# A change to a kernel

A Trainium2 kernel in raw Bass. Each change is traced through the code before it is run; then its result is given, and at the end why.

## The inputs

From the reference program:

~~~python
kernel_name = 'mk_dlrm_tower_d1_rec_r8_a5f555'
~~~

The reference program's inputs, by name, type and shape:

~~~text
dense_ctx: float32 [2048, 16]
ids: int32 [2048, 32]
tbl_0: float32 [1000, 64]
tbl_1: float32 [125000, 64]
tbl_2: float32 [1250, 64]
tbl_3: float32 [12500, 64]
tbl_4: float32 [12500, 64]
tbl_5: float32 [1250, 64]
tbl_6: float32 [1000, 64]
tbl_7: float32 [1000, 64]
tbl_8: float32 [12500, 64]
tbl_9: float32 [12500, 64]
tbl_10: float32 [125000, 64]
tbl_11: float32 [12500, 64]
tbl_12: float32 [125000, 64]
tbl_13: float32 [12500, 64]
tbl_14: float32 [1250, 64]
tbl_15: float32 [1000, 64]
tbl_16: float32 [1250, 64]
tbl_17: float32 [1250, 64]
tbl_18: float32 [12500, 64]
tbl_19: float32 [1000, 64]
tbl_20: float32 [12500, 64]
tbl_21: float32 [1000, 64]
tbl_22: float32 [1000, 64]
tbl_23: float32 [1000, 64]
tbl_24: float32 [1000, 64]
tbl_25: float32 [1000, 64]
tbl_26: float32 [1250, 64]
tbl_27: float32 [1250, 64]
tbl_28: float32 [1000, 64]
tbl_29: float32 [1000, 64]
tbl_30: float32 [1000, 64]
tbl_31: float32 [1000, 64]
W_top1: float32 [544, 512]
b_top1: float32 [512]
W_top2: float32 [512, 256]
b_top2: float32 [256]
W_top3: float32 [256, 1]
L0_rec_kernels: float32 [496, 64, 64]
~~~

## The kernel

This version passes the check below.

~~~python
import concourse.bass as bass
from concourse import mybir
from contextlib import ExitStack, nullcontext
P = 128
BATCH, FIELDS, DIM = 2048, 32, 64
DENSE = 16
N1, N2 = 512, 256
COUPLES = FIELDS // 2
TILE = 512
TILES = BATCH // TILE
ROWSETS = TILE // P
GATHER_SLOTS = 4
Y_SLOTS = 2
X_BANKS = 3
PROD_SLOTS = 4
QUADS = 4
STACK_SLOTS = 4
UNITS_PER_CHUNK = 64
RAW_CHUNKS = 16
RAW_SLOTS = 4
RAW_EARLY = 8
RAW_LATE_SLOTS = 2
def interaction_units():
    units = []
    for i in range(FIELDS - 2, -1, -1):
        couples = list(range((i + 1) // 2 if i % 2 else i // 2, COUPLES))
        if i % 2 == 0:
            couples.reverse()
        units += [(i, m) for m in couples]
    for j in range(0, len(units), 2):
        if units[j][1] > units[j + 1][1]:
            units[j], units[j + 1] = units[j + 1], units[j]
    return units
def single(unit):
    return unit[0] == 2 * unit[1]
UNITS = interaction_units()
PAIRS = FIELDS * (FIELDS - 1) // 2
BLOCKS = 2 * len(UNITS)
CHUNKS = len(UNITS) // UNITS_PER_CHUNK
RAW_BLOCKS = BLOCKS // RAW_CHUNKS
def last_product(wanted):
    return max(u // 2 for u, unit in enumerate(UNITS) if wanted(*unit))
def last_of_step(i):
    return last_product(lambda a, _: a == i)
def last_of_couple(m):
    return last_product(lambda _, b: b == m)
def first_of_step(i):
    return min(u for u, unit in enumerate(UNITS) if unit[0] == i) // 2
N_PROD = len(UNITS) // 2
N_GROUPS = N_PROD // 2
GROUPS_PER_CHUNK = UNITS_PER_CHUNK // QUADS
FIELDS_AT = first_of_step(0)
AHEAD = 6
assert N_PROD % Y_SLOTS == 0 and N_PROD % PROD_SLOTS == 0 and (FIELDS + 1) % X_BANKS == 0
def plan():
    lows = {0: [FIELDS - STACK_SLOTS, FIELDS - STACK_SLOTS - 1]}
    def low_after(j, latest):
        return max(j, min(j + 1 + j % 2, latest))
    order = [("high", FIELDS - STACK_SLOTS), ("high", FIELDS - STACK_SLOTS - 1)]
    group = 0
    for j in range(N_PROD):
        if j == FIELDS_AT:
            order.append(("fields",))
        order.append(("product", j))
        if j % 2 == 0 and j // 2 < RAW_CHUNKS - RAW_EARLY:
            order.append(("split k", RAW_EARLY + j // 2))
        if j == FIELDS_AT + 1:
            order.append(("read fields",))
        order += [("low", f) for f in lows.pop(j, ())]
        for i in range(FIELDS - 2, 0, -1):
            if last_of_step(i) == j:
                f = i - STACK_SLOTS
                if f >= 0:
                    order.append(("high", f))
                    lows.setdefault(low_after(j, first_of_step(f) - 1), []).append(f)
                if 0 <= f - 1 < FIELDS - AHEAD:
                    order.append(("transpose", f - 1))
        if j % 2 == 1 and j >= 3:
            order.append(("sum", group))
            group += 1
        for n, step in enumerate((1, 2, 3, 4, 6)):
            if j == FIELDS_AT + step:
                order.append(("transpose", 2 * FIELDS - 1 - n))
                if n < STACK_SLOTS - 1:
                    order.append(("high", 2 * FIELDS - 1 - n))
                    lows.setdefault(low_after(j, N_PROD - 1), []).append(2 * FIELDS - 1 - n)
    order.append(("sum", group))
    order.append(("transpose", 2 * FIELDS - AHEAD))
    assert not lows
    return order
ORDER = plan()
def z_row(u):
    c, r = divmod(u, UNITS_PER_CHUNK)
    s, q = divmod(r, QUADS)
    return c, 32 * q + 2 * s
def field_row(f):
    s, q = divmod(f // 2, QUADS)
    return 32 * q + 2 * s + f % 2
DENSE_ROW = 2 * (COUPLES // QUADS)
EVACS = [*range(CHUNKS - 1), CHUNKS, CHUNKS - 1]
N_EVACS = len(EVACS)
J1, J2 = N1 // P, N2 // P
MLP_STEPS = [(layer, b, j) for layer, n in ((1, J1), (2, J2), (3, 1)) for b in range(2) for j in range(n)]
MLP = len(MLP_STEPS)
MLP_PASSES = TILES // 2
def mlp_at(layer, b, j):
    return MLP_STEPS.index((layer, b, j))
def tower_program(nc, dense_t, ids, tables, pair_k, w1, b1, w2, b2, w3, sums, out):
    f32, f32r, i32 = mybir.dt.float32, mybir.dt.float32r, mybir.dt.int32
    ACT = mybir.ActivationFunctionType
    ALU = mybir.AluOpType
    with ExitStack() as ctx:
        def sb(name, shape, dt):
            return ctx.enter_context(nc.sbuf_tensor(name, shape, dt))
        def bank(name, shape):
            return ctx.enter_context(nc.psum_tensor(name, shape, f32))
        def sem(name):
            return ctx.enter_context(nc.semaphore(name))
        k_split = sb("k_split", [P, BLOCKS, DIM], f32r)
        x_hi = sb("x_hi", [P, STACK_SLOTS, TILE], f32r)
        x_lo = sb("x_lo", [P, STACK_SLOTS, TILE], f32r)
        xt = sb("xt", [P, COUPLES, TILE], f32)
        prod = sb("prod", [P, PROD_SLOTS, 2 * TILE], f32)
        rows = sb("rows", [P, GATHER_SLOTS, ROWSETS, 2, DIM], f32)
        twice = sb("twice", [P, 2, ROWSETS, 2, DIM], f32)
        sums_sb = sb("sums_sb", [P, TILE], f32)
        ids_now = sb("ids_now", [P, ROWSETS * FIELDS], i32)
        ones_strip = sb("ones_strip", [P, 62], f32)
        ident = sb("ident", [P, P], f32)
        b1_sb = sb("b1_sb", [P, J1], f32)
        b2_sb = sb("b2_sb", [P, J2], f32)
        w3_sb = sb("w3_sb", [P, J2], f32)
        xt_flat = xt[:, :, :].rearrange("p m b -> p (m b)")
        raw_cols = RAW_BLOCKS * DIM
        raw = [xt_flat[0:DIM, r * raw_cols:(r + 1) * raw_cols].rearrange("p (k e) -> p k e", e=DIM)
               for r in range(RAW_SLOTS)]
        prod_flat = prod[:, :, :].rearrange("p s b -> p (s b)").rearrange("p (s b) -> p s b", b=TILE)
        rows_flat = rows[:, :, :, :, :].rearrange("p s c h d -> p (s c h d)").rearrange(
            "p (s b) -> p s b", b=TILE)
        w1_sb = xt[:, COUPLES - CHUNKS - 1:COUPLES, :]
        w2_sb = twice[:, :, :, :, :].rearrange("p h c a d -> p (h c a d)").rearrange("p (k n) -> p k n", k=J1)
        h_in_first = COUPLES - 2 * (CHUNKS + 1)
        h_in = [xt[:, h_in_first:h_in_first + CHUNKS + 1, :], prod_flat[:, 0:CHUNKS + 1, :]]
        h1 = [xt[:, J2:J2 + J1, :], rows_flat]
        h2 = [xt[:, 0:J2, :], prod_flat[:, CHUNKS + 1:CHUNKS + 1 + J2, :]]
        y_sb = [prod_flat[0:1, CHUNKS + 1 + J2, :], sums_sb[0:1, :]]
        y_banks = [bank(f"y{i}", [P, 2, TILE]) for i in range(Y_SLOTS)]
        acc = bank("acc", [P, TILE])
        x_banks = [bank(f"x{i}", [P, TILE]) for i in range(X_BANKS)]
        mlp_bank = [y_banks[b // 2][:, b % 2, :] for b in range(2 * Y_SLOTS)] + \
            [x[:] for x in x_banks] + [acc[:]]
        ids_loaded = sem("ids_loaded")
        ident_zeroed = sem("ident_zeroed")
        strip_zeroed = sem("strip_zeroed")
        consts_made = sem("consts_made")
        raw_loaded = [sem(f"raw_loaded{r}") for r in range(RAW_SLOTS)]
        k_high = sem("k_high")
        k_ready = sem("k_ready")
        pool_passed = sem("pool_passed")
        act_passed = sem("act_passed")
        gathered = [sem(f"gathered{s}") for s in range(GATHER_SLOTS)]
        doubled = sem("doubled")
        transposed = sem("transposed")
        xt_copied = sem("xt_copied")
        high_made = sem("high_made")
        x_free = sem("x_free")
        y_full = sem("y_full")
        y_free = sem("y_free")
        summed = sem("summed")
        fields_summed = sem("fields_summed")
        acc_read = sem("acc_read")
        stored = sem("stored")
        small_loaded = sem("small_loaded")
        weights_loaded = sem("weights_loaded")
        h_loaded = [sem(f"h_loaded{b}") for b in range(2)]
        mlp_done = sem("mlp_done")
        mlp_read = sem("mlp_read")
        out_stored = [sem(f"out_stored{b}") for b in range(2)]
        block = ctx.enter_context(nc.Block())
        def before(t, n):
            return (t + 1) * n
        ROWS_IN = COUPLES // GATHER_SLOTS * ROWSETS * 2 * 16
        def raw_slot(r):
            if r < RAW_EARLY:
                return r % RAW_SLOTS, r // RAW_SLOTS
            s = (r - RAW_EARLY) % RAW_LATE_SLOTS
            return s, RAW_EARLY // RAW_SLOTS + (r - RAW_EARLY) // RAW_LATE_SLOTS
        def nth(f):
            return FIELDS - 1 - f
        X_USES = FIELDS + 1
        def in_tile(t, f):
            return (t, f) if f < FIELDS else (t + 1, f - FIELDS)
        def guard(engine, t, f):
            return engine.If(t < TILES - 1) if f >= FIELDS else nullcontext()
        @block.gpsimd
        def _(pool):
            pool.memset(ident[:], 0.0).then_inc(ident_zeroed, 1)
            pool.wait_ge(ident_zeroed, 1)
            pool.affine_select(out=ident[:], in_=ident[:], compare_op=ALU.not_equal, fill=1.0, base=0,
                               pattern=[[-1, P]], channel_multiplier=1).then_inc(consts_made, 1)
            with pool.Fori(0, TILES) as t:
                pool.dma_start(ids_now[:], ids[:, bass.ds(t, 1), :].rearrange("p o n -> p (o n)")
                               ).then_inc(ids_loaded, 16)
                pool.wait_ge(ids_loaded, 16 * (t + 1))
                pool.sem_inc(pool_passed, 1)
                for k in range(COUPLES):
                    m, s = COUPLES - 1 - k, k % GATHER_SLOTS
                    pool.wait_ge(doubled, before(t, FIELDS) + 2 * (k - GATHER_SLOTS) + 2)
                    pool.sem_inc(pool_passed, 1)
                    for h in (1, 0):
                        for c in range(ROWSETS):
                            f = 2 * m + h
                            pool.indirect_dma_start(
                                out=rows[:, s, c, h, :], out_offset=None, in_=tables[f],
                                in_offset=bass.IndirectOffsetOnAxis(
                                    ap=ids_now[:, c * FIELDS + f:c * FIELDS + f + 1], axis=0)
                            ).then_inc(gathered[s], 16)
                for s in range(GATHER_SLOTS):
                    pool.wait_ge(gathered[s], before(t, ROWS_IN))
                    pool.sem_inc(pool_passed, 1)
        @block.sync
        def _(sp):
            for r in range(RAW_CHUNKS):
                s, used = raw_slot(r)
                if used:
                    sp.wait_ge(k_ready, max(q for q in range(r) if raw_slot(q)[0] == s) + 1)
                sp.dma_start(raw[s],
                             pair_k[:, r * raw_cols:(r + 1) * raw_cols].rearrange("p (k e) -> p k e", e=DIM)
                             ).then_inc(raw_loaded[s], 16)
            sp.dma_start(b1_sb[:], b1).then_inc(small_loaded, 16)
            sp.dma_start(b2_sb[:], b2).then_inc(small_loaded, 16)
            sp.dma_start(w3_sb[:], w3).then_inc(small_loaded, 16)
            def store_sums(t, n):
                if EVACS[n] == CHUNKS:
                    sp.wait_ge(x_free, X_USES * (t + 1))
                else:
                    sp.wait_ge(acc_read, before(t, CHUNKS) + EVACS[n] + 1)
                sp.dma_start(sums[EVACS[n], :, bass.ds(t * TILE, TILE)], sums_sb[:]).then_inc(stored, 16)
            with sp.Fori(0, TILES - 1) as t:
                for n in range(N_EVACS):
                    store_sums(t, n)
            t = TILES - 1
            for n in range(N_EVACS - 1):
                store_sums(t, n)
            sp.wait_ge(transposed, TILES * FIELDS)
            sp.dma_start(w2_sb, w2).then_inc(weights_loaded, 16)
            sp.wait_ge(y_free, before(t, N_PROD) + last_of_couple(COUPLES - CHUNKS - 1) + 1)
            sp.dma_start(w1_sb, w1).then_inc(weights_loaded, 16)
            def load_h(n, b):
                cols = bass.ds(n * TILE, TILE)
                lo, hi = DENSE_ROW, DENSE_ROW + DENSE
                sp.dma_start(h_in[b][:, 0:CHUNKS, :], sums[0:CHUNKS, :, cols].rearrange("c p b -> p c b")
                             ).then_inc(h_loaded[b], 16)
                sp.dma_start(h_in[b][0:lo, CHUNKS, :], sums[CHUNKS, 0:lo, cols]).then_inc(h_loaded[b], 16)
                sp.dma_start(h_in[b][lo:hi, CHUNKS, :], dense_t[:, cols]).then_inc(h_loaded[b], 16)
                sp.dma_start(h_in[b][hi:P, CHUNKS, :], sums[CHUNKS, hi:P, cols]).then_inc(h_loaded[b], 16)
            sp.wait_ge(y_free, before(t, N_PROD) + last_of_couple(h_in_first) + 1)
            sp.wait_ge(stored, 16 * (N_EVACS + 1))
            load_h(0, 0)
            store_sums(t, N_EVACS - 1)
            sp.wait_ge(summed, before(t, N_GROUPS) + N_GROUPS)
            sp.wait_ge(stored, 16 * (TILES * N_EVACS + 1))
            load_h(1, 1)
            with sp.Fori(1, MLP_PASSES) as i:
                for b in range(2):
                    sp.wait_ge(mlp_done, i * MLP + mlp_at(1, b, J1 - 1) + 1)
                    load_h(2 * i + b, b)
        @block.scalar
        def _(act):
            act.sem_inc(acc_read, CHUNKS)
            act.sem_inc(stored, 16)
            act.sem_inc(doubled, FIELDS)
            act.sem_inc(mlp_read, MLP)
            for b in range(2):
                act.sem_inc(out_stored[b], 16)
            def double(t, f):
                k, s = nth(f) // 2, nth(f) // 2 % GATHER_SLOTS
                act.wait_ge(gathered[s], ROWS_IN * t + (k // GATHER_SLOTS + 1) * (ROWSETS * 32))
                nc.scalar.copy(twice[:, f % 2, :, :, :],
                               rows[:, s, :, f % 2:f % 2 + 1, :].to_broadcast([P, ROWSETS, 2, DIM])
                               ).then_inc(doubled, 1)
            def copy_field(t, f):
                act.wait_ge(transposed, FIELDS * t + nth(f) + 1)
                act.wait_ge(y_free, before(t, N_PROD) - N_PROD + last_of_couple(f // 2) + 1)
                part = slice(DIM * (f % 2), DIM * (f % 2) + DIM)
                nc.scalar.copy(xt[part, f // 2, :], x_banks[nth(f) % X_BANKS][part, :]).then_inc(xt_copied, 1)
            def make_high(t, f):
                if f == FIELDS - 1 - STACK_SLOTS:
                    act.wait_ge(x_free, X_USES * t + 1)
                elif f < FIELDS - STACK_SLOTS:
                    act.wait_ge(y_full, before(t, N_PROD) + last_of_step(f + STACK_SLOTS) + 1)
                else:
                    act.wait_ge(y_full, before(t, N_PROD) - N_PROD
                                + last_of_step(f + STACK_SLOTS - FIELDS) + 1)
                nc.scalar.copy(x_hi[:, f % STACK_SLOTS, :], x_banks[nth(f) % X_BANKS][:]
                               ).then_inc(high_made, 1)
            def k_high_part(r):
                s, used = raw_slot(r)
                act.wait_ge(raw_loaded[s], 16 * (used + 1))
                nc.scalar.copy(k_split[0:DIM, r * RAW_BLOCKS:(r + 1) * RAW_BLOCKS, :], raw[s]
                               ).then_inc(k_high, 1)
            for r in range(RAW_EARLY):
                k_high_part(r)
            double(0, FIELDS - 1)
            double(0, FIELDS - 2)
            act.wait_ge(k_ready, RAW_EARLY)
            for f in range(FIELDS - 1, FIELDS - 1 - AHEAD, -1):
                copy_field(0, f)
                double(0, f - 2)
                if f > FIELDS - STACK_SLOTS:
                    make_high(0, f)
            with act.Fori(0, TILES) as t:
                for what in ORDER:
                    if what[0] == "transpose":
                        f = what[1]
                        with guard(act, t, f):
                            copy_field(*in_tile(t, f))
                        with guard(act, t, f if f >= 2 else FIELDS):
                            double(*in_tile(t, f - 2 if f >= 2 else f - 2 + 2 * FIELDS))
                    elif what[0] == "split k":
                        with act.If(t < 1):
                            k_high_part(what[1])
                            if what[1] == RAW_CHUNKS - 1:
                                act.wait_ge(k_ready, RAW_CHUNKS)
                                act.sem_inc(act_passed, 1)
                    elif what[0] == "high":
                        with guard(act, t, what[1]):
                            make_high(*in_tile(t, what[1]))
                    elif what[0] == "sum" and what[1] % GROUPS_PER_CHUNK == GROUPS_PER_CHUNK - 1:
                        act.wait_ge(summed, before(t, N_GROUPS) + what[1] + 1)
                        n = EVACS.index(what[1] // GROUPS_PER_CHUNK)
                        act.wait_ge(stored, 16 * (t * N_EVACS + n + 1))
                        nc.scalar.copy(sums_sb[:], acc[:]).then_inc(acc_read, 1)
            act.wait_ge(y_free, before(TILES - 1, N_PROD) + N_PROD)
            act.wait_ge(summed, before(TILES - 1, N_GROUPS) + N_GROUPS)
            act.wait_ge(stored, 16 * (TILES * N_EVACS + 1))
            act.wait_ge(small_loaded, 48)
            with act.Fori(0, MLP_PASSES) as i:
                for n, (layer, b, j) in enumerate(MLP_STEPS):
                    act.wait_ge(mlp_done, before(i, MLP) + n + 1)
                    src = mlp_bank[n % 8]
                    if layer == 1:
                        nc.scalar.activation(h1[b][:, j, :], src, ACT.Relu, bias=b1_sb[:, j:j + 1]
                                             ).then_inc(mlp_read, 1)
                    elif layer == 2:
                        nc.scalar.activation(h2[b][:, j, :], src, ACT.Relu, bias=b2_sb[:, j:j + 1]
                                             ).then_inc(mlp_read, 1)
                    else:
                        act.wait_ge(out_stored[b], 16 * (i + 1))
                        nc.scalar.copy(y_sb[b], src[0:1, :]).then_inc(mlp_read, 1)
                        act.wait_ge(mlp_read, before(i, MLP) + n + 1)
                        act.dma_start(out[0:1, bass.ds((2 * i + b) * TILE, TILE)], y_sb[b]
                                      ).then_inc(out_stored[b], 16)
            for b in range(2):
                act.wait_ge(out_stored[b], 16 * (MLP_PASSES + 1))
        @block.vector
        def _(dve):
            dve.memset(ones_strip[:], 0.0).then_inc(strip_zeroed, 1)
            dve.wait_ge(strip_zeroed, 1)
            dve.memset(ones_strip[0:DIM, 30:31], 1.0).then_inc(consts_made, 1)
            dve.memset(ones_strip[DIM:P, 31:32], 1.0).then_inc(consts_made, 1)
            dve.sem_inc(y_free, N_PROD)
            def k_low_part(r):
                blocks = slice(r * RAW_BLOCKS, (r + 1) * RAW_BLOCKS)
                dve.wait_ge(k_high, r + 1)
                nc.vector.tensor_tensor(k_split[DIM:P, blocks, :], raw[raw_slot(r)[0]],
                                        k_split[0:DIM, blocks, :], ALU.subtract).then_inc(k_ready, 1)
            for r in range(RAW_EARLY):
                k_low_part(r)
            def make_low(t, f):
                x = x_banks[nth(f) % X_BANKS]
                dve.wait_ge(xt_copied, FIELDS * t + nth(f) + 1)
                dve.wait_ge(high_made, FIELDS * t + nth(f) + 1)
                nc.vector.tensor_tensor(x_lo[:, f % STACK_SLOTS, :], x[:], x_hi[:, f % STACK_SLOTS, :],
                                        ALU.subtract).then_inc(x_free, 1)
            def multiply(t, j):
                dve.wait_ge(y_full, before(t, N_PROD) + j + 1)
                dve.wait_ge(summed, before(t, N_GROUPS) + (j - PROD_SLOTS) // 2 + 1)
                m0, m1 = UNITS[2 * j][1], UNITS[2 * j + 1][1]
                x = xt[:, m0:m0 + 2, :] if m1 > m0 else xt[:, m0:m0 + 1, :].to_broadcast([P, 2, TILE])
                nc.vector.tensor_tensor(prod[:, j % PROD_SLOTS, :].rearrange("p (a b) -> p a b", a=2),
                                        y_banks[j % Y_SLOTS][:, :, :], x, ALU.mult).then_inc(y_free, 1)
            def read_fields(t):
                dve.wait_ge(fields_summed, t + 1)
                dve.wait_ge(stored, 16 * (t * N_EVACS + CHUNKS))
                nc.vector.tensor_copy(sums_sb[:], x_banks[FIELDS % X_BANKS][:]).then_inc(x_free, 1)
            for f in range(FIELDS - 1, FIELDS - STACK_SLOTS, -1):
                make_low(0, f)
            with dve.Fori(0, TILES) as t:
                for what in ORDER:
                    if what[0] == "product":
                        multiply(t, what[1])
                    elif what[0] == "read fields":
                        read_fields(t)
                    elif what[0] == "split k":
                        with dve.If(t < 1):
                            k_low_part(what[1])
                    elif what[0] == "low":
                        with guard(dve, t, what[1]):
                            make_low(*in_tile(t, what[1]))
        @block.tensor
        def _(pe):
            pe.sem_inc(y_full, N_PROD)
            pe.sem_inc(summed, N_GROUPS)
            pe.sem_inc(mlp_done, MLP)
            pe.wait_ge(consts_made, 3)
            def transpose_field(t, f):
                pe.wait_ge(doubled, before(t, FIELDS) + nth(f) + 1)
                if not isinstance(t, int) or nth(f) >= X_BANKS:
                    pe.wait_ge(x_free, X_USES * t + nth(f) - X_BANKS + 1)
                for c in range(ROWSETS):
                    last = nc.tensor.transpose(x_banks[nth(f) % X_BANKS][:, P * c:P * c + P],
                                               twice[:, f % 2, c, :, :].rearrange("p a d -> p (a d)"), ident[:])
                last.then_inc(transposed, 1)
            def multiply_units(t, j):
                y = y_banks[j % Y_SLOTS]
                pe.wait_ge(y_free, before(t, N_PROD) + j - Y_SLOTS + 1)
                for a in range(2):
                    u = 2 * j + a
                    i = UNITS[u][0]
                    if j == first_of_step(i):
                        pe.wait_ge(x_free, X_USES * t + nth(i) + 1)
                    if 2 * u % RAW_BLOCKS == 0:
                        pe.wait_ge(k_ready, 2 * u // RAW_BLOCKS + 1)
                    k_unit = k_split[:, 2 * u:2 * u + 2, :].rearrange("p a e -> p (a e)")
                    for x, first in ((x_hi, True), (x_lo, False)):
                        last = nc.tensor.matmul(y[:, a, :], k_unit, x[:, i % STACK_SLOTS, :],
                                                start=first, stop=not first)
                last.then_inc(y_full, 1)
            def sum_group(t, g):
                c, s = divmod(g, GROUPS_PER_CHUNK)
                if s == 0:
                    pe.wait_ge(acc_read, before(t, CHUNKS) + c)
                pe.wait_ge(y_free, before(t, N_PROD) + 2 * g + 2)
                for q in range(QUADS):
                    last = nc.tensor.matmul(
                        acc[32 * q:32 * q + 32, :], ones_strip[:, 30 - 2 * s:62 - 2 * s],
                        prod[:, (2 * g + q // 2) % PROD_SLOTS, (q % 2) * TILE:(q % 2 + 1) * TILE],
                        start=s == 0, stop=s == GROUPS_PER_CHUNK - 1)
                last.then_inc(summed, 1)
            def sum_fields(t):
                pe.wait_ge(x_free, X_USES * t + nth(0) + 1)
                for s in range(COUPLES // QUADS):
                    for q in range(QUADS):
                        last = nc.tensor.matmul(x_banks[FIELDS % X_BANKS][32 * q:32 * q + 32, :],
                                                ones_strip[:, 30 - 2 * s:62 - 2 * s],
                                                xt[:, QUADS * s + q, :],
                                                start=s == 0, stop=s == COUPLES // QUADS - 1)
                last.then_inc(fields_summed, 1)
            for f in range(FIELDS - 1, FIELDS - 1 - AHEAD, -1):
                transpose_field(0, f)
            with pe.Fori(0, TILES) as t:
                for what in ORDER:
                    if what[0] == "transpose":
                        with guard(pe, t, what[1]):
                            transpose_field(*in_tile(t, what[1]))
                    elif what[0] == "product":
                        multiply_units(t, what[1])
                    elif what[0] == "sum":
                        sum_group(t, what[1])
                    elif what[0] == "fields":
                        sum_fields(t)
            pe.wait_ge(y_free, before(TILES - 1, N_PROD) + N_PROD)
            pe.wait_ge(weights_loaded, 32)
            pe.wait_ge(small_loaded, 48)
            with pe.Fori(0, MLP_PASSES) as i:
                for n, (layer, b, j) in enumerate(MLP_STEPS):
                    if layer == 1 and j == 0:
                        pe.wait_ge(h_loaded[b], 64 * (i + 1))
                    elif layer == 2 and j == 0:
                        pe.wait_ge(mlp_read, before(i, MLP) + mlp_at(1, b, J1 - 1) + 1)
                    elif layer == 3:
                        pe.wait_ge(mlp_read, before(i, MLP) + mlp_at(2, b, J2 - 1) + 1)
                    if n == 7:
                        pe.wait_ge(acc_read, before(TILES - 1, CHUNKS) + CHUNKS)
                    held = n - 8 if n >= 8 else max(x for x in range(MLP) if x % 8 == n) - MLP
                    pe.wait_ge(mlp_read, before(i, MLP) + held + 1)
                    w, x, k = ((w1_sb, h_in, CHUNKS + 1), (w2_sb, h1, J1), (None, h2, J2))[layer - 1]
                    dst = mlp_bank[n % 8] if layer < 3 else mlp_bank[n % 8][0:1, :]
                    for c in range(k):
                        lhs = w3_sb[:, c:c + 1] if layer == 3 else w[:, c, j * P:(j + 1) * P]
                        last = nc.tensor.matmul(dst, lhs, x[b][:, c, :], start=c == 0, stop=c == k - 1)
                    last.then_inc(mlp_done, 1)
def kernel(**inputs):
    import numpy as np
    import concourse.bacc as bacc
    from concourse.bass_utils import run_bass_kernel_spmd
    f32 = mybir.dt.float32
    nc = bacc.Bacc("TRN2", target_bir_lowering=False, num_devices=1)
    arrays = {}
    def dram_in(name, a):
        a = np.ascontiguousarray(a)
        arrays[name] = a
        return nc.dram_tensor(name, a.shape, mybir.dt.from_np(a.dtype), kind="ExternalInput").ap()
    ids = np.asarray(inputs["ids"]).reshape(TILES, ROWSETS, P, FIELDS).transpose(2, 0, 1, 3)
    ids = ids.reshape(P, TILES, ROWSETS * FIELDS)
    index = {}
    for i in range(FIELDS):
        for j in range(i + 1, FIELDS):
            index[(i, j)] = len(index)
    pair_k = np.asarray(inputs["L0_rec_kernels"])
    k = np.zeros((DIM, BLOCKS, DIM), pair_k.dtype)
    w_top1 = np.asarray(inputs["W_top1"])
    w1 = np.zeros((CHUNKS + 1, P, N1), w_top1.dtype)
    for u, (i, m) in enumerate(UNITS):
        c, row = z_row(u)
        for h in ((1,) if single((i, m)) else (0, 1)):
            k[:, 2 * u + h] = pair_k[index[(i, 2 * m + h)]]
            w1[c, row + h] = w_top1[FIELDS + index[(i, 2 * m + h)]]
    for f in range(FIELDS):
        w1[CHUNKS, field_row(f)] = w_top1[f]
    w1[CHUNKS, DENSE_ROW:DENSE_ROW + DENSE] = w_top1[FIELDS + PAIRS:]
    args = [
        dram_in("dense_t", np.asarray(inputs["dense_ctx"]).T),
        dram_in("ids", ids),
        [dram_in(f"tbl_{f}", np.asarray(inputs[f"tbl_{f}"])) for f in range(FIELDS)],
        dram_in("pair_k", k.reshape(DIM, BLOCKS * DIM)),
        dram_in("w1", w1.transpose(1, 0, 2)),
        dram_in("b1", np.asarray(inputs["b_top1"]).reshape(J1, P).T),
        dram_in("w2", np.asarray(inputs["W_top2"]).reshape(J1, P, N2).transpose(1, 0, 2)),
        dram_in("b2", np.asarray(inputs["b_top2"]).reshape(J2, P).T),
        dram_in("w3", np.asarray(inputs["W_top3"]).reshape(J2, P).T),
        nc.dram_tensor("sums", (CHUNKS + 1, P, BATCH), f32).ap(),
        nc.dram_tensor("out", (1, BATCH), f32, kind="ExternalOutput").ap(),
    ]
    tower_program(nc, *args)
    r = run_bass_kernel_spmd(nc, [arrays], core_ids=[0])
    return r.results[0]["out"].reshape(BATCH, 1)
~~~

## The check

Each version is built for the chip and then run in the instruction-level simulator with its race detector on. The run must end, and the outputs must be finite and agree with the reference within bounds. A version can fail by a data race, a semaphore race, a deadlock, NaN or inf, wrong values, a read of memory that it has not written, or a refusal by the build. The simulator fills memory that was never written with NaN and refuses most reads of bytes that still belong to an earlier tile.

## Change 1, to the kernel above

~~~diff
--- before.py
+++ after.py
@@ -6,6 +6,7 @@
 DENSE = 16
 N1, N2 = 512, 256
 COUPLES = FIELDS // 2
+FIELD_QUADS = FIELDS // 4
 TILE = 512
 TILES = BATCH // TILE
 ROWSETS = TILE // P
@@ -22,30 +23,45 @@
 RAW_LATE_SLOTS = 2
 def interaction_units():
     units = []
-    for i in range(FIELDS - 2, -1, -1):
-        couples = list(range((i + 1) // 2 if i % 2 else i // 2, COUPLES))
-        if i % 2 == 0:
-            couples.reverse()
-        units += [(i, m) for m in couples]
+    for quad in range(FIELD_QUADS - 1, -1, -1):
+        a, b, c, d = range(4 * quad, 4 * quad + 4)
+        above = range(COUPLES - 1, 2 * quad + 1, -1)
+        units += [(i, m) for i in (d, c, b) for m in above]
+        units += [(b, COUPLES), (c, COUPLES + 1)]
+        units += [(a, m) for m in (*above, 2 * quad + 1)]
     for j in range(0, len(units), 2):
         if units[j][1] > units[j + 1][1]:
             units[j], units[j + 1] = units[j + 1], units[j]
     return units
-def single(unit):
-    return unit[0] == 2 * unit[1]
+def couple_fields(i, m):
+    first = 4 * (i // 4)
+    if m == COUPLES:
+        return first, first + 3
+    if m == COUPLES + 1:
+        return first + 1, first + 3
+    return 2 * m, 2 * m + 1
 UNITS = interaction_units()
 PAIRS = FIELDS * (FIELDS - 1) // 2
 BLOCKS = 2 * len(UNITS)
-CHUNKS = len(UNITS) // UNITS_PER_CHUNK
+CHUNKS = -(-len(UNITS) // UNITS_PER_CHUNK)
 RAW_BLOCKS = BLOCKS // RAW_CHUNKS
 def last_product(wanted):
     return max(u // 2 for u, unit in enumerate(UNITS) if wanted(*unit))
 def last_of_step(i):
     return last_product(lambda a, _: a == i)
 def last_of_couple(m):
-    return last_product(lambda _, b: b == m)
+    return last_product(lambda a, b: b == m or b >= COUPLES and a // 4 == m // 2)
+def last_of_quad(quad):
+    return last_product(lambda a, b: a // 4 == quad and b >= COUPLES)
 def first_of_step(i):
     return min(u for u, unit in enumerate(UNITS) if unit[0] == i) // 2
+def stack_slot(f):
+    return STACK_SLOTS - 1 if f == 0 else (FIELDS - 2 - f) % STACK_SLOTS
+def slot_before(f):
+    g = f + 1
+    while g % FIELDS == FIELDS - 1 or stack_slot(g % FIELDS) != stack_slot(f):
+        g += 1
+    return g if g < FIELDS else g - 2 * FIELDS
 N_PROD = len(UNITS) // 2
 N_GROUPS = N_PROD // 2
 GROUPS_PER_CHUNK = UNITS_PER_CHUNK // QUADS
@@ -53,10 +69,11 @@
 AHEAD = 6
 assert N_PROD % Y_SLOTS == 0 and N_PROD % PROD_SLOTS == 0 and (FIELDS + 1) % X_BANKS == 0
 def plan():
-    lows = {0: [FIELDS - STACK_SLOTS, FIELDS - STACK_SLOTS - 1]}
+    first = FIELDS - 1 - STACK_SLOTS
+    lows = {0: [first]}
     def low_after(j, latest):
         return max(j, min(j + 1 + j % 2, latest))
-    order = [("high", FIELDS - STACK_SLOTS), ("high", FIELDS - STACK_SLOTS - 1)]
+    order = [("high", first)]
     group = 0
     for j in range(N_PROD):
         if j == FIELDS_AT:
@@ -68,22 +85,27 @@
             order.append(("read fields",))
         order += [("low", f) for f in lows.pop(j, ())]
         for i in range(FIELDS - 2, 0, -1):
-            if last_of_step(i) == j:
-                f = i - STACK_SLOTS
-                if f >= 0:
-                    order.append(("high", f))
-                    lows.setdefault(low_after(j, first_of_step(f) - 1), []).append(f)
-                if 0 <= f - 1 < FIELDS - AHEAD:
-                    order.append(("transpose", f - 1))
+            if max(map(last_of_step, range(i, FIELDS - 1))) == j:
+                for f in range(first - 1, -1, -1):
+                    if slot_before(f) == i:
+                        order.append(("high", f))
+                        lows.setdefault(low_after(j, first_of_step(f) - 1), []).append(f)
+                if i - 5 >= 0:
+                    order.append(("transpose", i - 5))
+                if i % 4 == 3:
+                    order.append(("extra", i // 4))
         if j % 2 == 1 and j >= 3:
             order.append(("sum", group))
             group += 1
         for n, step in enumerate((1, 2, 3, 4, 6)):
             if j == FIELDS_AT + step:
-                order.append(("transpose", 2 * FIELDS - 1 - n))
-                if n < STACK_SLOTS - 1:
-                    order.append(("high", 2 * FIELDS - 1 - n))
-                    lows.setdefault(low_after(j, N_PROD - 1), []).append(2 * FIELDS - 1 - n)
+                f = 2 * FIELDS - 1 - n
+                order.append(("transpose", f))
+                if 1 <= n < STACK_SLOTS:
+                    order.append(("high", f))
+                    lows.setdefault(low_after(j, N_PROD - 1), []).append(f)
+                if n == 3:
+                    order.append(("extra", 2 * FIELD_QUADS - 1))
     order.append(("sum", group))
     order.append(("transpose", 2 * FIELDS - AHEAD))
     assert not lows
@@ -96,6 +118,8 @@
 def field_row(f):
     s, q = divmod(f // 2, QUADS)
     return 32 * q + 2 * s + f % 2
+def ends_chunk(g):
+    return g % GROUPS_PER_CHUNK == GROUPS_PER_CHUNK - 1 or g == N_GROUPS - 1
 DENSE_ROW = 2 * (COUPLES // QUADS)
 EVACS = [*range(CHUNKS - 1), CHUNKS, CHUNKS - 1]
 N_EVACS = len(EVACS)
@@ -119,7 +143,7 @@
         k_split = sb("k_split", [P, BLOCKS, DIM], f32r)
         x_hi = sb("x_hi", [P, STACK_SLOTS, TILE], f32r)
         x_lo = sb("x_lo", [P, STACK_SLOTS, TILE], f32r)
-        xt = sb("xt", [P, COUPLES, TILE], f32)
+        xt = sb("xt", [P, COUPLES + 2, TILE], f32)
         prod = sb("prod", [P, PROD_SLOTS, 2 * TILE], f32)
         rows = sb("rows", [P, GATHER_SLOTS, ROWSETS, 2, DIM], f32)
         twice = sb("twice", [P, 2, ROWSETS, 2, DIM], f32)
@@ -163,6 +187,7 @@
         transposed = sem("transposed")
         xt_copied = sem("xt_copied")
         high_made = sem("high_made")
+        extra_made = sem("extra_made")
         x_free = sem("x_free")
         y_full = sem("y_full")
         y_free = sem("y_free")
@@ -187,7 +212,9 @@
             return s, RAW_EARLY // RAW_SLOTS + (r - RAW_EARLY) // RAW_LATE_SLOTS
         def nth(f):
             return FIELDS - 1 - f
-        X_USES = FIELDS + 1
+        X_USES = FIELDS
+        def freed(t, f):
+            return X_USES * t + nth(f)
         def in_tile(t, f):
             return (t, f) if f < FIELDS else (t + 1, f - FIELDS)
         def guard(engine, t, f):
@@ -285,15 +312,20 @@
                 part = slice(DIM * (f % 2), DIM * (f % 2) + DIM)
                 nc.scalar.copy(xt[part, f // 2, :], x_banks[nth(f) % X_BANKS][part, :]).then_inc(xt_copied, 1)
             def make_high(t, f):
-                if f == FIELDS - 1 - STACK_SLOTS:
-                    act.wait_ge(x_free, X_USES * t + 1)
-                elif f < FIELDS - STACK_SLOTS:
-                    act.wait_ge(y_full, before(t, N_PROD) + last_of_step(f + STACK_SLOTS) + 1)
-                else:
-                    act.wait_ge(y_full, before(t, N_PROD) - N_PROD
-                                + last_of_step(f + STACK_SLOTS - FIELDS) + 1)
-                nc.scalar.copy(x_hi[:, f % STACK_SLOTS, :], x_banks[nth(f) % X_BANKS][:]
+                g = slot_before(f)
+                act.wait_ge(y_full, before(t, N_PROD) + (last_of_step(g) if g >= 0 else
+                                                         last_of_step(g + FIELDS) - N_PROD) + 1)
+                nc.scalar.copy(x_hi[:, stack_slot(f), :], x_banks[nth(f) % X_BANKS][:]
                                ).then_inc(high_made, 1)
+            def make_extra(t, quad):
+                last = last_of_quad(quad + 1) if quad < FIELD_QUADS - 1 else last_of_quad(0) - N_PROD
+                act.wait_ge(y_free, before(t, N_PROD) + last + 1)
+                act.wait_ge(xt_copied, FIELDS * t + nth(4 * quad) + 1)
+                nc.scalar.copy(xt[0:DIM, COUPLES, :], xt[0:DIM, 2 * quad, :]).then_inc(extra_made, 1)
+                nc.scalar.copy(xt[0:DIM, COUPLES + 1, :], xt[DIM:P, 2 * quad, :]).then_inc(extra_made, 1)
+                nc.scalar.copy(xt[DIM:P, COUPLES:COUPLES + 2, :],
+                               xt[DIM:P, 2 * quad + 1:2 * quad + 2, :].to_broadcast([DIM, 2, TILE])
+                               ).then_inc(extra_made, 1)
             def k_high_part(r):
                 s, used = raw_slot(r)
                 act.wait_ge(raw_loaded[s], 16 * (used + 1))
@@ -307,8 +339,10 @@
             for f in range(FIELDS - 1, FIELDS - 1 - AHEAD, -1):
                 copy_field(0, f)
                 double(0, f - 2)
-                if f > FIELDS - STACK_SLOTS:
+                if FIELDS - 1 > f >= FIELDS - STACK_SLOTS:
                     make_high(0, f)
+                if f == FIELDS - STACK_SLOTS:
+                    make_extra(0, FIELD_QUADS - 1)
             with act.Fori(0, TILES) as t:
                 for what in ORDER:
                     if what[0] == "transpose":
@@ -323,10 +357,14 @@
                             if what[1] == RAW_CHUNKS - 1:
                                 act.wait_ge(k_ready, RAW_CHUNKS)
                                 act.sem_inc(act_passed, 1)
+                    elif what[0] == "extra":
+                        with guard(act, t, 4 * what[1]):
+                            make_extra(*((t, what[1]) if what[1] < FIELD_QUADS else
+                                         (t + 1, what[1] - FIELD_QUADS)))
                     elif what[0] == "high":
                         with guard(act, t, what[1]):
                             make_high(*in_tile(t, what[1]))
-                    elif what[0] == "sum" and what[1] % GROUPS_PER_CHUNK == GROUPS_PER_CHUNK - 1:
+                    elif what[0] == "sum" and ends_chunk(what[1]):
                         act.wait_ge(summed, before(t, N_GROUPS) + what[1] + 1)
                         n = EVACS.index(what[1] // GROUPS_PER_CHUNK)
                         act.wait_ge(stored, 16 * (t * N_EVACS + n + 1))
@@ -370,21 +408,24 @@
             def make_low(t, f):
                 x = x_banks[nth(f) % X_BANKS]
                 dve.wait_ge(xt_copied, FIELDS * t + nth(f) + 1)
-                dve.wait_ge(high_made, FIELDS * t + nth(f) + 1)
-                nc.vector.tensor_tensor(x_lo[:, f % STACK_SLOTS, :], x[:], x_hi[:, f % STACK_SLOTS, :],
+                dve.wait_ge(high_made, (FIELDS - 1) * t + nth(f))
+                nc.vector.tensor_tensor(x_lo[:, stack_slot(f), :], x[:], x_hi[:, stack_slot(f), :],
                                         ALU.subtract).then_inc(x_free, 1)
             def multiply(t, j):
                 dve.wait_ge(y_full, before(t, N_PROD) + j + 1)
                 dve.wait_ge(summed, before(t, N_GROUPS) + (j - PROD_SLOTS) // 2 + 1)
+                for a, m in UNITS[2 * j:2 * j + 2]:
+                    if m >= COUPLES:
+                        dve.wait_ge(extra_made, 3 * (FIELD_QUADS * t + FIELD_QUADS - a // 4))
                 m0, m1 = UNITS[2 * j][1], UNITS[2 * j + 1][1]
-                x = xt[:, m0:m0 + 2, :] if m1 > m0 else xt[:, m0:m0 + 1, :].to_broadcast([P, 2, TILE])
+                x = xt[:, m0:m1 + 1:m1 - m0, :] if m1 > m0 else xt[:, m0:m0 + 1, :].to_broadcast([P, 2, TILE])
                 nc.vector.tensor_tensor(prod[:, j % PROD_SLOTS, :].rearrange("p (a b) -> p a b", a=2),
                                         y_banks[j % Y_SLOTS][:, :, :], x, ALU.mult).then_inc(y_free, 1)
             def read_fields(t):
                 dve.wait_ge(fields_summed, t + 1)
                 dve.wait_ge(stored, 16 * (t * N_EVACS + CHUNKS))
                 nc.vector.tensor_copy(sums_sb[:], x_banks[FIELDS % X_BANKS][:]).then_inc(x_free, 1)
-            for f in range(FIELDS - 1, FIELDS - STACK_SLOTS, -1):
+            for f in range(FIELDS - 2, FIELDS - 1 - STACK_SLOTS, -1):
                 make_low(0, f)
             with dve.Fori(0, TILES) as t:
                 for what in ORDER:
@@ -406,8 +447,10 @@
             pe.wait_ge(consts_made, 3)
             def transpose_field(t, f):
                 pe.wait_ge(doubled, before(t, FIELDS) + nth(f) + 1)
-                if not isinstance(t, int) or nth(f) >= X_BANKS:
-                    pe.wait_ge(x_free, X_USES * t + nth(f) - X_BANKS + 1)
+                if nth(f) == X_BANKS:
+                    pe.wait_ge(xt_copied, FIELDS * t + 1)
+                elif not isinstance(t, int) or nth(f) > X_BANKS:
+                    pe.wait_ge(x_free, X_USES * t + nth(f) - X_BANKS + (nth(f) < X_BANKS))
                 for c in range(ROWSETS):
                     last = nc.tensor.transpose(x_banks[nth(f) % X_BANKS][:, P * c:P * c + P],
                                                twice[:, f % 2, c, :, :].rearrange("p a d -> p (a d)"), ident[:])
@@ -419,12 +462,12 @@
                     u = 2 * j + a
                     i = UNITS[u][0]
                     if j == first_of_step(i):
-                        pe.wait_ge(x_free, X_USES * t + nth(i) + 1)
-                    if 2 * u % RAW_BLOCKS == 0:
-                        pe.wait_ge(k_ready, 2 * u // RAW_BLOCKS + 1)
+                        pe.wait_ge(x_free, freed(t, i))
+                    if u == 0 or (2 * u + 1) // RAW_BLOCKS > (2 * u - 1) // RAW_BLOCKS:
+                        pe.wait_ge(k_ready, (2 * u + 1) // RAW_BLOCKS + 1)
                     k_unit = k_split[:, 2 * u:2 * u + 2, :].rearrange("p a e -> p (a e)")
                     for x, first in ((x_hi, True), (x_lo, False)):
-                        last = nc.tensor.matmul(y[:, a, :], k_unit, x[:, i % STACK_SLOTS, :],
+                        last = nc.tensor.matmul(y[:, a, :], k_unit, x[:, stack_slot(i), :],
                                                 start=first, stop=not first)
                 last.then_inc(y_full, 1)
             def sum_group(t, g):
@@ -436,10 +479,10 @@
                     last = nc.tensor.matmul(
                         acc[32 * q:32 * q + 32, :], ones_strip[:, 30 - 2 * s:62 - 2 * s],
                         prod[:, (2 * g + q // 2) % PROD_SLOTS, (q % 2) * TILE:(q % 2 + 1) * TILE],
-                        start=s == 0, stop=s == GROUPS_PER_CHUNK - 1)
+                        start=s == 0, stop=ends_chunk(g))
                 last.then_inc(summed, 1)
             def sum_fields(t):
-                pe.wait_ge(x_free, X_USES * t + nth(0) + 1)
+                pe.wait_ge(x_free, freed(t, 0))
                 for s in range(COUPLES // QUADS):
                     for q in range(QUADS):
                         last = nc.tensor.matmul(x_banks[FIELDS % X_BANKS][32 * q:32 * q + 32, :],
@@ -504,9 +547,10 @@
     w1 = np.zeros((CHUNKS + 1, P, N1), w_top1.dtype)
     for u, (i, m) in enumerate(UNITS):
         c, row = z_row(u)
-        for h in ((1,) if single((i, m)) else (0, 1)):
-            k[:, 2 * u + h] = pair_k[index[(i, 2 * m + h)]]
-            w1[c, row + h] = w_top1[FIELDS + index[(i, 2 * m + h)]]
+        for h, f in enumerate(couple_fields(i, m)):
+            pair = index[(min(i, f), max(i, f))]
+            k[:, 2 * u + h] = pair_k[pair] if i < f else pair_k[pair].T
+            w1[c, row + h] = w_top1[FIELDS + pair]
     for f in range(FIELDS):
         w1[CHUNKS, field_row(f)] = w_top1[f]
     w1[CHUNKS, DENSE_ROW:DENSE_ROW + DENSE] = w_top1[FIELDS + PAIRS:]
~~~

### Trace

1. Hunks in order.
 - Units and helpers: `interaction_units` is rebuilt by quads of fields, with pseudo-couples 16 and 17. `couple_fields`, `last_of_quad`, `stack_slot` and `slot_before` are new. `CHUNKS` is rounded up, and `last_of_couple` is widened.
 - `plan()`: the first lows and highs change, and the events "high", "low", "transpose" and "extra" are re-timed.
 - `ends_chunk`; `xt` gains two columns; semaphore `extra_made`; `X_USES` becomes 32; `freed`.
 - ACT: `make_high` uses `slot_before`, and `make_extra` fills `xt` columns 16 and 17.
 - DVE: `make_low` count, `multiply` wait and stepped `xt` slice, prologue lows 30, 29, 28.
 - PE: `transpose_field` waits, `x_free` and `k_ready` waits, stack slot, `stop` flag.
 - Host: transposed kernels and `w1` rows.

2. Counts. Quad q gives 4(14-2q)+3 = 59-8q units, 248 in all. So N_PROD = 124, N_GROUPS = 62, CHUNKS = 4, BLOCKS = 496 and RAW_BLOCKS = 31. `xt` grows by 4096 bytes per partition and `k_split` shrinks by 16*64*4 = 4096, so space is level. Four raw slots need 4*1984 = 7936 columns, within 18*512 = 9216.

3. Do the quads cover every pair? Inside a quad (a,b,c,d), unit (b,16) gives b·a and b·d, (c,17) gives c·b and c·d, and (a,2q+1) gives a·c and a·d. That is all six. Where i > f the host stores `pair_k[pair].T`, which keeps the bilinear form. Closed.

4. `make_extra`: column 16 gets a on the low half and column 17 gets b, moved from partitions 64–127 to 0–63; d is broadcast to both high halves. Each side starts at 0 or 64 and takes its partitions from dim 0, as the Trainium skill's SBUF page requires. Its wait `xt_copied >= FIELDS * t + nth(4 * quad) + 1` is 4 for quad 7 at t = 0, after the four copies 31..28 issued before it. Product 0 waits `extra_made >= 3`. The tail places extra 15 after product FIELDS_AT+4 = 120, while last_of_quad(0) = 116. Closed.

5. First units after swaps: 0 (29,16), 1 (30,17), 2 (28,15), 3 (27,15), 4 (27,14), 5 (26,15), 6 (26,14), 7 (25,15), 8 (25,14), 9 (25,16), 10 (24,15), 11 (26,17), 12 (24,13), 13 (24,14). Quad 5 starts at unit 14: field 23 holds 14–17 and field 22 starts at unit 18, product 9. A pair such as 14 and 16 makes the slice `14:17:2`, two columns. Legal.

6. Is each raw wait right with 31 blocks per chunk? A unit that straddles a boundary waits `(2 * u + 1) // RAW_BLOCKS + 1`, which names the chunk of its second block. Closed.

7. X-bank reuse. Field n-th in order uses bank n%3, so it must follow the low of n-3. Lows are freed as 30→1, 29→2, …, so x_free reads 32t + nth. For n > 3 the wait is `X_USES * t + nth(f) - X_BANKS`, which is exact. For n = 3 the wait is on the xt copy of field 31, which has no low. For n = 0, 1, 2 it is 32t-2, 32t-1, 32t, matching lows 1 and 0 and the fields read of the previous tile. The values are right; whether PE can reach each one depends on `plan()`.

8. Plan at j = 0 (t = 0). Order opens with high 27, product 0, low 27. Steps 30 and 29 both end at product 0: high 26, transpose 25, high 25, transpose 24. Lows 26 and 25 go to `low_after(0, ...)` = 1. Transpose 25 (n = 6) needs x_free 3, given by the DVE prologue. Transpose 24 (n = 7) needs 4, low 27, which DVE does after multiply 0. PE issued product 0 before. Proceeds.

9. j = 1: step 28 ends. High 24; low 24 goes to min(3, 4) = 3; transpose 23 (n = 8) needs x_free 5, low 26 at j = 1. Proceeds. j = 2: step 27 ends. High 23; low 23 goes to 3; transpose 22 (n = 9) needs 6, low 25 at j = 1; then extra 6, which waits on product 0. Proceeds. j = 3: lows 24 and 23 bring x_free to 8.

10. j = 5: `max(map(last_of_step, range(i, FIELDS - 1)))` is 5 for i = 26, from unit 11, and also for i = 25. For i = 26, slot_before(22) = 26, so high 22 is appended. Its low goes to `max(j, min(j + 1 + j % 2, latest))` = max(5, min(7, 8)) = 7. Transpose 21 (n = 10) needs 7 and has it. For i = 25: high 21, its low also at 7; transpose 20 (n = 11) needs 8 and has it.

11. j = 6: last_of_step(24) = 6, from units 12 and 13. So i = 24 appends high 20 and `("transpose", i - 5)` = transpose 19. Can PE pass it? nth(19) = 12, so the wait is `x_free >= 12 - 3 = 9`. Ones so far: lows 30, 29, 28, 27, 26, 25, 24, 23, eight in total. The ninth is low 22, and `read_fields` comes only near product 117.

12. Where is low 22? `order += [("low", f) for f in lows.pop(j, ())]` places it at j = 7, after product 7. On DVE the program order is multiply 6, the split, multiply 7, low 22. `multiply` waits `y_full >= before(t, N_PROD) + j + 1` = 124 + 8 = 132. The increment to 132 comes from product 7 on PE, issued after transpose 19 in the same `ORDER`. PE therefore sits at x_free 9 with x_free at 8, and DVE at y_full 132 with y_full at 131.

13. Could another path break the cycle? Only `make_low` and `read_fields` increment x_free, both on DVE. Only `multiply_units` increments y_full after the initial 124, on PE. A waiting queue does not run the instructions behind its wait. In the earlier plan, the gap between steps 26 and 24 spanned several products, so the low landed before the transpose; here the two ends are products 5 and 6, and odd 5 rounds the low to 7.

14. Other places, briefly. `high_made` has 31 per tile with order 30..0, matching `(FIELDS - 1) * t + nth(f)`. The last chunk has 14 groups and `stop=ends_chunk(g)` closes it. Field 0 takes slot 3 after field 3, whose steps end at product 101. No fault was found there, and none comes earlier than product 7.

15. Weighing. The cycle between PE's transpose 19 and DVE's multiply 7 is met in tile 0 on every schedule, since both are in-order queues. No racing access was found before it. The forecast is a hang.

Verdict before the run: it deadlocks (chance of passing: 3 in 100).

### Result

The version deadlocked.

~~~text
DeadlockException: Deadlock detected!
simulate(): machine quiescent with 13 timeline(s) still parked — deadlock:
  Core 0: PE waits for DVE, DVE waits for PE.
  The program has branches, so an instruction said to be still to come may never run.
  Core 0: PE is stuck at I-2827 (Matmult, kernel.py:455): x_free (Sem121) is 8 and must be >= 9. DVE I-1572 (TensorTensor, kernel.py:412) adds 1 on each pass of its loop, and DVE is stuck in that loop at I-1662; 31 more instructions would add to it.
  Core 0: DVE is stuck at I-1662 (EventSemaphore, just before kernel.py:422): y_full (Sem122) is 131 and must be >= 132. PE I-2700 (Matmult, kernel.py:470) adds 1 on each pass of its loop, and PE is stuck in that loop at I-2827; 123 more instructions would add to it.
  Core 0: PL is stuck at I-384 (EventSemaphore, just before kernel.py:240): doubled (Sem116) is 46 and must be >= 48. ACT I-765 (TensorCopy, kernel.py:306) adds 1 on each pass of its loop, and ACT is stuck in that loop at I-851; 31 more instructions would add to it.
  Core 0: SP is stuck at I-560 (DMACopy, kernel.py:254): k_ready (Sem109) is 12 and must be >= 13. DVE I-1559 (TensorTensor, kernel.py:40
~~~

## Trying a fix

Steps 11 and 12 found it: PE, x_free 8 of 9, is transpose 19; DVE, y_full 131 of 132, is multiply 7, ahead of low 22. The `j % 2` in `low_after` sets it off. Low 22 must follow product 6; one line does that without delaying transposes. The message is cut after SP.

~~~diff
--- before.py
+++ after.py
@@ -73,5 +73,5 @@
     lows = {0: [first]}
     def low_after(j, latest):
-        return max(j, min(j + 1 + j % 2, latest))
+        return max(j, min(j + 1, latest))
     order = [("high", first)]
     group = 0
~~~

Lows 22 and 21 now follow product 6, so x_free reaches 10 before transpose 19 needs 9. The other transposes have their low at or before their own product, and the lows stay in field order. Low 24 moves to product 2 and low 29 of the next tile to product 120, after their highs. The remaining risk is a later fault, in values or a race, that the hang hid; recounting the waits shows none. Chance of passing: 87 in 100.

The patched version passed the check.

The run confirms that the cycle is gone and no later fault was hidden; the patched version was not run on a chip. The patch cures the fault with every wait left in place. It gives up the rounding of lows filed at odd products, so such a low now sits one product earlier in DVE's queue, where its latest product allowed two. Moving transpose 19 behind product 7 in `plan()` is another place to mend (not run).

## Why change 1 failed

A queue does not pass an unmet wait, so the low that frees a transpose's bank must not sit behind a product issued after the transpose. The rule comes from the code's in-order queues. Before the change, steps 26 and 24 ended at products 4 and 7, and low 22 stood at product 5, ahead of transpose 19. A chip would hang too (not run): the hang page of the Trainium skill lists unsatisfiable semaphore waits as a cause.

The trace in hindsight. The forecast of a hang was right, and by the real cause. Steps 10 to 12 decided it. The message also fits two counts that the trace did not make. `k_ready` 12 is eight early chunks plus the splits at products 0, 2, 4 and 6. `doubled` 46 is 32 plus eight doubles in the prologue plus six with transposes 25 to 20. The patched version leaves the geometry, the extra columns and the straddling `k_ready` wait as they were, so those closings stand in the simulator.

To carry over. When a change re-times a static schedule shared by several queues, find for each wait the increment that meets it, and check that nothing ahead of that increment in its own queue waits, directly or through another queue, for work behind the first wait. Here that means that the low which frees a bank must not stand behind the multiply of a product that PE issues after the transpose into that bank.
